# A change to a kernel

A Trainium2 kernel in Tile for eight cores. Each change is traced through the code before it is run; then its result is given, and at the end why.

## The reference

~~~python
import numpy as np
import jax
import jax.numpy as jnp
def _softmax(x, axis=-1):
    return jax.nn.softmax(x, axis=axis)
def _gelu(x):
    return jax.nn.gelu(x, approximate=True)
def _silu(x):
    return jax.nn.silu(x)
def _sigmoid(x):
    return jax.nn.sigmoid(x)
def _layernorm(x, axis=-1, eps=1e-05):
    m = jnp.mean(x, axis=axis, keepdims=True)
    v = jnp.var(x, axis=axis, keepdims=True)
    return (x - m) / jnp.sqrt(v + eps)
def _scatter_add(tgt, idx, src, axis=0):
    return tgt.at[idx].add(src)
def _segment_sum(src, seg, n):
    return jax.ops.segment_sum(src, seg, n)
kernel_name = 'mk_adj_resnorm_d2_adj_r2_9cea06'
def setup_float32(seed: int=0):
    np.random.seed(seed)
    _w = jnp.asarray
    def _rec_inputs():
        import jax
        import jax.numpy as jnp
        _gk = jax.random.key(0)
        x = -9.806e-05 + 1 * jax.random.normal(jax.random.fold_in(_gk, 1), (4096, 128), jnp.float32)
        _w = (1.0 + jnp.arange(4096, dtype=jnp.float32)) ** (-0.5)
        _w = _w / _w.mean()
        _pij = jnp.clip(0.000976562 * _w[:, None] * _w[None, :], 0.0, 1.0)
        _a = jax.random.uniform(jax.random.fold_in(_gk, 2), (4096, 4096)) < _pij
        _a = jnp.logical_or(_a, jnp.eye(4096, dtype=bool))
        _af = _a.astype(jnp.float32)
        _af = _af * jax.random.uniform(jax.random.fold_in(_gk, 3), (4096, 4096), jnp.float32, 0.05, 1)
        adj = _af
        return (x, adj)
    x, adj = _rec_inputs()
    def _L0_gnn_setup():
        import jax, jax.numpy as jnp
        import numpy as np
        def _lap_mul(A, x):
            d = 1.0 / jnp.sqrt(jnp.sum(A, axis=-1))
            return d[:, None] * (A @ (d[:, None] * x))
        key = jax.random.key(0)
        k1, k2, k3, k4, k5, k6 = jax.random.split(key, 6)
        N, D_IN, D_OUT = (2048, 128, 128)
        x = jax.random.normal(k1, (N, D_IN), dtype=jnp.float32)
        A = jax.random.uniform(k2, (N, N), dtype=jnp.float32)
        s1 = 1.0 / np.sqrt(D_IN)
        W1 = jax.random.uniform(k3, (D_IN, D_OUT), minval=-s1, maxval=s1, dtype=jnp.float32)
        b1 = jax.random.uniform(k4, (D_OUT,), minval=-s1, maxval=s1, dtype=jnp.float32)
        W2 = jax.random.uniform(k5, (D_IN, D_OUT), minval=-s1, maxval=s1, dtype=jnp.float32)
        b2 = jax.random.uniform(k6, (D_OUT,), minval=-s1, maxval=s1, dtype=jnp.float32)
        return {'x': x, 'A': A, 'W1': W1, 'b1': b1, 'W2': W2, 'b2': b2, 'sigma': 1, 'k': 4}
    _L0_gnn_all = _L0_gnn_setup()
    _L0_gnn_in = {k: v for k, v in _L0_gnn_all.items() if k in ('W1', 'b1', 'W2', 'b2')}
    del _L0_gnn_all
    def _L1_gnn_setup():
        import jax, jax.numpy as jnp
        import numpy as np
        N = 4096
        D = 128
        key = jax.random.key(0)
        kx, ka, kw1, kw2 = jax.random.split(key, 4)
        x = jax.random.normal(kx, (N, D), dtype=jnp.float32)
        A = jax.random.uniform(ka, (N, N), dtype=jnp.float32)
        s = 0.05
        W1 = jax.random.normal(kw1, (D, D), dtype=jnp.float32) * s
        b1 = jnp.zeros((D,), dtype=jnp.float32)
        W2 = jax.random.normal(kw2, (D, D), dtype=jnp.float32) * s
        b2 = jnp.zeros((D,), dtype=jnp.float32)
        return {'x': x, 'A': A, 'W1': W1, 'b1': b1, 'W2': W2, 'b2': b2}
    _L1_gnn_all = _L1_gnn_setup()
    _L1_gnn_in = {k: v for k, v in _L1_gnn_all.items() if k in ('W1', 'b1', 'W2', 'b2')}
    del _L1_gnn_all
    return {'x': x, 'adj': adj, 'L0_gnn_W1': _L0_gnn_in['W1'], 'L0_gnn_b1': _L0_gnn_in['b1'], 'L0_gnn_W2': _L0_gnn_in['W2'], 'L0_gnn_b2': _L0_gnn_in['b2'], 'L1_gnn_W1': _L1_gnn_in['W1'], 'L1_gnn_b1': _L1_gnn_in['b1'], 'L1_gnn_W2': _L1_gnn_in['W2'], 'L1_gnn_b2': _L1_gnn_in['b2']}
def reference_float32(x, adj, L0_gnn_W1, L0_gnn_b1, L0_gnn_W2, L0_gnn_b2, L1_gnn_W1, L1_gnn_b1, L1_gnn_W2, L1_gnn_b2):
    import jax
    import jax.numpy as jnp
    def _L0_gnn_ref(x, A, W1, b1, W2, b2, sigma, k):
        import jax, jax.numpy as jnp
        import numpy as np
        def _lap_mul(A, x):
            d = 1.0 / jnp.sqrt(jnp.sum(A, axis=-1))
            return d[:, None] * (A @ (d[:, None] * x))
        z = _lap_mul(A, x) @ W1 + b1
        z = jax.nn.leaky_relu(z, negative_slope=0.1)
        sq = jnp.sum(z * z, axis=-1)
        d2 = sq[:, None] + sq[None, :] - 2.0 * (z @ z.T)
        d2 = jnp.maximum(d2, 0.0)
        S = jnp.sqrt(d2 + 1e-10)
        S = jnp.exp(-S / (2.0 * sigma))
        order = jnp.argsort(-S, axis=-1)
        ranks = jnp.argsort(order, axis=-1)
        S = jnp.where(ranks < k, S, 0.0)
        A2 = S + A
        out = _lap_mul(A2, x) @ W2 + b2
        return out
    def _L1_gnn_ref(x, A, W1, b1, W2, b2):
        import jax, jax.numpy as jnp
        import numpy as np
        N = 4096
        D = 128
        h = jax.nn.relu(jnp.matmul(A, jnp.matmul(x, W1)) + b1)
        h = jax.nn.relu(jnp.matmul(A, jnp.matmul(h, W2)) + b2)
        return h
    x = _layernorm(x + _L0_gnn_ref(x, adj, L0_gnn_W1, L0_gnn_b1, L0_gnn_W2, L0_gnn_b2, 1, 4), axis=-1)
    x = _layernorm(x + _L1_gnn_ref(x, adj, L1_gnn_W1, L1_gnn_b1, L1_gnn_W2, L1_gnn_b2), axis=-1)
    return x
_drawn_inputs = setup_float32
def setup_float32(seed=0):
    import zlib
    import numpy as np
    out = dict(_drawn_inputs(seed))
    spreads = {'L1_gnn_b1': (0.0, 0.1), 'L1_gnn_b2': (0.0, 0.1)}
    factors = {}
    for name, (base, spread) in spreads.items():
        noise = np.random.default_rng([zlib.crc32(name.encode()), seed]).standard_normal(out[name].shape)
        drawn = base * np.exp(spread * noise) if base else spread * noise
        out[name] = jnp.asarray(drawn.astype(out[name].dtype))
    for name, factor in factors.items():
        out[name] = (out[name] * factor).astype(out[name].dtype)
    return out
def setup_inputs():
    return {k: jnp.asarray(v).astype(jnp.bfloat16) for k, v in setup_float32(0).items()}
def reference(**inputs):
    out = reference_float32(**{k: v.astype(jnp.float32) for k, v in inputs.items()})
    return jax.tree.map(lambda v: v.astype(jnp.bfloat16), out)
~~~

## The kernel

This version passes the check below.

~~~python
from concourse import mybir, bass
F32 = mybir.dt.float32
BF = mybir.dt.bfloat16
F16 = mybir.dt.float16
I32 = mybir.dt.int32
U32 = mybir.dt.uint32
ACTF = mybir.ActivationFunctionType
ALU = mybir.AluOpType
AX = mybir.AxisListType
BETA = 2.0 ** -10
def input_shard_spec():
    s = (("core_a", "core_b", "hbm"), None)
    return {"x": s, "adj": s}
def kernel(tc, ins, outs):
    nc = tc.nc
    out = outs[0]
    te, ve, se, ge = nc.tensor, nc.vector, nc.scalar, nc.gpsimd
    with tc.sbuf_pool(name="sb", bufs=1) as sb, tc.psum_pool(name="ps", bufs=1) as pp, tc.tile_pool(
        name="dr", bufs=1, space=bass.MemoryType.DRAM
    ) as dr:
        A = sb.tile([128, 3, 4096], BF, name="A")
        AT = sb.tile([128, 8, 4, 512], BF, name="AT")
        xs = sb.tile([128, 4, 128], BF, name="xs")
        wts = {k: sb.tile([128, 128], BF, name=k) for k in ("L0_gnn_W1", "L0_gnn_W2", "L1_gnn_W1", "L1_gnn_W2")}
        Y1 = sb.tile([128, 4, 8, 128], F16, name="Y1")
        Z = sb.tile([128, 4, 8, 128], F16, name="Z")
        R = sb.tile([128, 8, 4, 128], BF, name="R")
        Y2 = sb.tile([128, 4, 8, 129], BF, name="Y2")
        X1 = sb.tile([128, 4, 8, 128], BF, name="X1")
        H2 = sb.tile([128, 4, 8, 128], BF, name="H2")
        FIN = sb.tile([128, 8, 4, 128], BF, name="FIN")
        T = dr.tile([4096, 128], BF, name="T")
        K = [sb.tile([128, 4120], F32, name="K%d" % i) for i in range(2)]
        with tc.collective(
            replica_groups=[list(range(8))],
            shared_outs=[Y1[:], Z[:], R[:], Y2[:], X1[:], H2[:], FIN[:], T[:]],
            sems=30,
        ) as cc, tc.manual_schedule():
            sems = list(cc.sems)
            def bcast(dst, src, pat, acq=None):
                s = sems.pop(0)
                inc = cc.remote_dma_broadcast_einops(dst, src, remote_sem=s, repeat=pat)
                cc.wait_inc(s, inc, acquire=[dst if acq is None else acq])
            def big(dt=F32, n=1024):
                return pp.tile([128, 1024 if dt == F32 else 2048], dt, name="big", tag="big", bufs=3)
            def misc(dt=F32, n=512):
                return big(dt)
            def acc(dt=F32):
                return pp.tile([128, 512 if dt == F32 else 1024], dt, name="acc", tag="acc", bufs=2)
            xv = ins["x"][:, :].rearrange("(p t) f -> p t f", p=128)
            av = ins["adj"][:, :].rearrange("(p t) j -> p t j", p=128)
            se.preload_act_table_set("natural_log_exp_and_others")
            se.dma_start(out=xs[:], in_=xv)
            brow = {k: sb.tile([1, 128], BF, name=k + "r") for k in ("L0_gnn_b1", "L0_gnn_b2", "L1_gnn_b2")}
            b1c0 = sb.tile([128, 1], BF, name="b1c0")
            for k in ("L0_gnn_W1", "L0_gnn_W2"):
                se.dma_start(out=wts[k][:], in_=ins[k][:, :])
            for k in brow:
                se.dma_start(out=brow[k][:], in_=ins[k][:].unsqueeze(0))
            pieces = [(t, h * 2048, 2048) for t in range(3) for h in range(2)] + [(3, q * 1024, 1024) for q in range(4)]
            def At(t, c0):
                if t == 3:
                    return A[:, 1, c0:c0 + 1024]
                return A[:, t, c0:c0 + 2048]
            def load(eng, *idx):
                for i in idx:
                    t, c0, n = pieces[i]
                    eng.dma_start(out=At(t, c0), in_=av[:, t, c0:c0 + n])
            load(nc.sync, 0, 1, 2, 3, 4)
            def load_rest():
                nc.sync.dma_start(out=b1c0[:], in_=ins["L1_gnn_b1"][:].unsqueeze(1))
                for k in ("L1_gnn_W1", "L1_gnn_W2"):
                    nc.sync.dma_start(out=wts[k][:], in_=ins[k][:, :])
            zero = sb.tile([128, 512], BF, name="zero")
            ve.memset(zero[:], 0.0)
            onesb = sb.tile([128, 128], BF, name="onesb")
            ve.memset(onesb[:], 1.0)
            def warm(n):
                junkp = misc()
                for _ in range(n):
                    te.matmul(junkp[:, 0:512], lhsT=zero[:, 0:128], rhs=zero[:], start=True, stop=True)
            warm(9)
            dif = sb.tile([128, 128], I32, name="dif")
            ge.iota(dif[:], pattern=[[1, 128]], base=0, channel_multiplier=-1)
            idb = sb.tile([128, 128], BF, name="idb")
            ve.tensor_scalar(idb[:], dif[:], 0.0, None, ALU.is_equal)
            idh = sb.tile([128, 128], F16, name="idh")
            ve.tensor_copy(out=idh[:], in_=idb[:])
            negb = sb.tile([128, 128], BF, name="negb")
            ve.memset(negb[:], -1.0)
            ve.memset(R[:], 0.0)
            eps5 = sb.tile([128, 1], F32, name="eps5")
            ve.memset(eps5[:], 1e-5)
            iop = sb.tile([128, 1], I32, name="iop")
            ge.iota(iop[:], pattern=[[0, 1]], base=0, channel_multiplier=1)
            iopf = sb.tile([128, 1], F32, name="iopf")
            ioh = sb.tile([128, 32], I32, name="ioh")
            ge.iota(ioh[:], pattern=[[1, 4], [512, 8]], base=0, channel_multiplier=0)
            iohf = sb.tile([128, 32], F16, name="iohf")
            for i in range(2):
                ge.iota(K[i][:, 0:4096].bitcast(U32), pattern=[[1, 4], [512, 8], [4, 128]], base=0,
                        channel_multiplier=0)
            xT = sb.tile([128, 512], BF, name="xT")
            xw1 = sb.tile([128, 4, 128], F32, name="xw1")
            xw2 = sb.tile([128, 4, 129], BF, name="xw2")
            xb = sb.tile([128, 4, 128], F32, name="xb")
            b1c = sb.tile([128, 1], F32, name="b1c")
            b2k = sb.tile([128, 128], BF, name="b2k")
            def xside1():
                m = misc(BF, 1024)
                for t in range(4):
                    te.transpose(m[:, t * 128:(t + 1) * 128], xs[:, t, :], idb[:])
                ve.tensor_copy(out=xT[:], in_=m[:, 0:512])
            def xside2():
                m = misc()
                for t in range(4):
                    te.matmul(m[:, t * 128:(t + 1) * 128], lhsT=xT[:, t * 128:(t + 1) * 128], rhs=wts["L0_gnn_W1"][:],
                              start=(t == 0), stop=(t == 3), skip_group_check=True)
                ve.tensor_copy(out=xw1[:].rearrange("p t f -> p (t f)"), in_=m[:, 0:512])
            def xside2b():
                m = big()
                for t in range(4):
                    te.matmul(m[:, t * 128:(t + 1) * 128], lhsT=xT[:, t * 128:(t + 1) * 128], rhs=wts["L0_gnn_W2"][:],
                              start=(t == 0), stop=(t == 3), skip_group_check=True)
                return m
            def xside2c(m):
                ve.tensor_copy(out=xw2[:, :, 0:128], in_=m[:, 0:512].rearrange("p (t f) -> p t f", t=4))
                ge.memset(xw2[:, :, 128], 1.0)
            mbs = sb.tile([128, 384], F32, name="mbs")
            def xside3():
                m = misc()
                for i, k in enumerate(("L0_gnn_b1", "L0_gnn_b2", "L1_gnn_b2")):
                    te.matmul(m[:, i * 128:(i + 1) * 128], lhsT=onesb[0:1, :], rhs=brow[k][:], start=(i == 0),
                              stop=(i == 2), skip_group_check=True)
                return m
            def xside4():
                for t in range(4):
                    ve.tensor_tensor(xb[:, t, :], mbs[:, 128:256], xs[:, t, :], ALU.add)
                ve.tensor_scalar(b2k[:], mbs[:, 256:384], 1.0 / 128, None, ALU.mult)
                ve.tensor_copy(out=iopf[:], in_=iop[:])
                ve.tensor_scalar(iohf[:], ioh[:], -1792.0, None, ALU.add)
                ve.tensor_copy(out=b1c[:], in_=b1c0[:])
            deg = sb.tile([128, 4], F32, name="deg")
            degp = sb.tile([128, 3, 2], F32, name="degp")
            ld = sb.tile([128, 4], F32, name="ld")
            d = sb.tile([128, 4], F32, name="d")
            y1 = sb.tile([128, 4, 128], F16, name="y1")
            def piece(t, c0, n, mid=None):
                ptt = big(BF, 2048)
                for q in range(n // 128):
                    a, tj = q // 4, q % 4
                    te.transpose(ptt[:, q * 128:(q + 1) * 128], At(t, c0)[:, a * 512 + tj:a * 512 + 512:4], idb[:])
                def evac(eng, a, m):
                    o = AT[:, c0 // 512 + a:c0 // 512 + a + m, :, t * 128:(t + 1) * 128]
                    i = ptt[:, a * 512:(a + m) * 512].rearrange("p (a b c) -> p a b c", a=m, b=4)
                    if eng is se:
                        se.activation(out=o, in_=i, func=ACTF.Copy)
                    else:
                        ve.tensor_copy(out=o, in_=i)
                for a in range(0, n // 512, 2):
                    evac(ve, a, 2)
                    if a == 0 and mid is not None:
                        mid()
            def accum(t, c0, n):
                junk = sb.tile([128, 2048], BF, name="junk", tag="junk", bufs=1)
                se.activation(out=junk[:], in_=At(t, c0), func=ACTF.Copy,
                              accum_out=degp[:, t, c0 // 2048:c0 // 2048 + 1])
            def degree(t):
                if t < 3:
                    se.activation(out=ld[:, t:t + 1], in_=degp[:, t, 0:1], func=ACTF.Ln, bias=degp[:, t, 1:2])
                else:
                    pd = misc()
                    for r in range(8):
                        for tj in range(4):
                            te.matmul(pd[:, 0:1], lhsT=AT[:, r, tj, t * 128:(t + 1) * 128], rhs=onesb[:, 0:1],
                                      start=(r == 0 and tj == 0), stop=(r == 7 and tj == 3))
                    se.activation(out=ld[:, t:t + 1], in_=pd[:, 0:1], func=ACTF.Ln)
                se.activation(out=d[:, t:t + 1], in_=ld[:, t:t + 1], func=ACTF.Exp, scale=-0.5)
                se.activation(out=y1[:, t, :], in_=xw1[:, t, :], func=ACTF.Copy, scale=d[:, t:t + 1])
                bcast(Y1[:, t, :, :], y1[:, t, :], "R p f -> S p R f")
                if t < 3:
                    ge.tensor_tensor(deg[:, t:t + 1], degp[:, t, 0:1], degp[:, t, 1:2], ALU.add)
                else:
                    ve.tensor_copy(out=deg[:, t:t + 1], in_=pd[:, 0:1])
            a1 = [acc(), acc()]
            def reg(a, t):
                return a[t % 2][:, (t // 2) * 128:(t // 2 + 1) * 128]
            def lap(a, Y, t, tj, start=False, stop=False, rs=range(8)):
                for r in rs:
                    te.matmul(a(t), lhsT=AT[:, r, tj, t * 128:(t + 1) * 128],
                              rhs=Y[:, tj, r, 0:128], start=start and r == 0, stop=stop and r == 7,
                              skip_group_check=True)
            def lap1(t, tj, rs=range(8)):
                lap(lambda t: reg(a1, t), Y1, t, tj, start=(tj == 0 and t < 2), stop=(tj == 3), rs=rs)
            xside1()
            accum(*pieces[0])
            accum(*pieces[1])
            piece(*pieces[0], mid=xside2)
            degree(0)
            load(se, 5)
            piece(*pieces[1])
            accum(*pieces[2])
            piece(*pieces[2])
            accum(*pieces[3])
            mb = xside3()
            piece(*pieces[3])
            ve.tensor_copy(out=mbs[:], in_=mb[:, 0:384])
            load(nc.sync, 6, 7, 8, 9)
            load_rest()
            degree(1)
            accum(*pieces[4])
            piece(*pieces[4])
            lap1(0, 0)
            lap1(1, 0)
            m2 = xside2b()
            xside2c(m2)
            accum(*pieces[5])
            piece(*pieces[5])
            degree(2)
            piece(*pieces[6])
            lap1(2, 0)
            piece(*pieces[7])
            lap1(0, 1)
            piece(*pieces[8])
            lap1(1, 1)
            piece(*pieces[9])
            lap1(2, 1)
            degree(3)
            lap1(3, 0)
            lap1(3, 1)
            bcast(T[:, :].rearrange("(r p t) f -> r p t f", r=8, t=4), xw2[:, :, 0:128], "R p t f -> S R p t f", T[:, :])
            xside4()
            for t in range(4):
                lap1(t, 2)
            zv = sb.tile([128, 4, 128], F32, name="zv")
            zn = sb.tile([128, 4, 128], F16, name="zn")
            zT = sb.tile([128, 4, 128], F16, name="zT")
            z2 = sb.tile([128, 4, 128], F16, name="z2")
            sq = sb.tile([128, 4], F32, name="sq")
            hm = sb.tile([128, 4, 3], BF, name="hm")
            r1 = sb.tile([128, 4], F32, name="r1")
            rT = sb.tile([3, 4, 128], BF, name="rT")
            cs = sb.tile([128, 4], F32, name="cs")
            al = sb.tile([128, 4], F32, name="al")
            nb = sb.tile([128, 4], F32, name="nb")
            ncs = sb.tile([128, 4], F32, name="ncs")
            def z_v(t):
                c = slice(t, t + 1)
                ve.scalar_tensor_tensor(zv[:, t, :], reg(a1, t), d[:, c], mbs[:, 0:128], ALU.mult, ALU.add)
            def z_n(t):
                ve.scalar_tensor_tensor(zn[:, t, :], zv[:, t, :], 0.1, zv[:, t, :], ALU.mult, ALU.max)
                junk = sb.tile([128, 128], F32, name="zsq", tag="zsq", bufs=2)
                se.activation(out=junk[:], in_=zn[:, t, :], func=ACTF.Square, accum_out=sq[:, t:t + 1])
            def z_t(t):
                zp[t] = acc(F16) if t == 3 else misc(F16)
                te.transpose(zp[t][:, 0:128], zn[:, t, :], idh[:])
            def sq_split(a, b, i, eng=ve):
                c = slice(a, b)
                if i == 0:
                    eng.tensor_copy(out=hm[:, c, 0], in_=sq[:, c])
                elif i == 1:
                    eng.tensor_tensor(r1[:, c], sq[:, c], hm[:, c, 0], ALU.subtract)
                elif i == 2:
                    eng.tensor_copy(out=hm[:, c, 1], in_=r1[:, c])
                else:
                    eng.tensor_tensor(hm[:, c, 2], r1[:, c], hm[:, c, 1], ALU.subtract)
            def sq_t(t):
                pr = acc(BF) if t > 1 else misc(BF)
                te.transpose(pr[0:3, 0:128], hm[:, t, :], idb[:])
                return pr
            def sq_send(t, pr):
                ve.tensor_copy(out=rT[:, t, :], in_=pr[0:3, 0:128])
                bcast(R[0:3, :, t, :], rT[:, t, :], "R p c -> S p R c")
            def key_scale(a, b, i):
                c = slice(a, b)
                if i == 0:
                    ve.tensor_scalar(cs[:, c], sq[:, c], mu[:], 1e-18, ALU.add, ALU.add)
                    ge.tensor_scalar(ncs[:, c], cs[:, c], -1.0, None, ALU.mult)
                elif i == 1:
                    ve.reciprocal(al[:, c], cs[:, c])
                elif i == 2:
                    ve.scalar_tensor_tensor(nb[:, c], al[:, c], -1.0, sq[:, c], ALU.mult, ALU.mult)
                else:
                    ve.tensor_scalar(nb[:, c], nb[:, c], -BETA, None, ALU.add)
            zp = {}
            mu = sb.tile([128, 1], F32, name="mu")
            mj = sb.tile([128, 4], F32, name="mj")
            def z_e(t):
                if t == 3:
                    ve.tensor_copy(out=zT[:, t, :], in_=zp[t][:, 0:128])
                    ve.tensor_scalar(z2[:, t, :], zp[t][:, 0:128], 2.0, None, ALU.mult)
                    return
                se.activation(out=zT[:, t, :], in_=zp[t][:, 0:128], func=ACTF.Copy)
                se.activation(out=z2[:, t, :], in_=zp[t][:, 0:128], func=ACTF.Copy, scale=2.0)
            def z_b(t):
                bcast(Z[:, t, :, :], zT[:, t, :], "R p c -> S p R c")
            def warm_big(n):
                j = big()
                for _ in range(n):
                    te.matmul(j[:, 0:512], lhsT=zero[:, 0:128], rhs=zero[:], start=True, stop=True)
            def sp(t, *ii):
                for i in ii:
                    sq_split(t, t + 1, i)
            def sp(t, *ii):
                for i in ii:
                    sq_split(t, t + 1, i)
            lap1(0, 3)
            z_v(0)
            lap1(1, 3)
            z_n(0)
            z_v(1)
            lap1(2, 3, range(4))
            z_t(0)
            z_e(0)
            z_b(0)
            lap1(2, 3, range(4, 8))
            z_n(1)
            sp(0, 0, 1, 2, 3)
            lap1(3, 3, range(4))
            z_t(1)
            z_e(1)
            z_v(2)
            lap1(3, 3, range(4, 8))
            pr = sq_t(0)
            pm = big()
            te.matmul(pm[:, 0:1], lhsT=onesb[:], rhs=hm[:, 0:1, 0], start=True, stop=True)
            se.activation(out=mu[:], in_=pm[:, 0:1], func=ACTF.Copy, scale=1.0 / (128 * 16))
            for i in range(3):
                sq_split(1, 2, i, ge)
            sq_send(0, pr)
            z_b(1)
            sq_split(1, 2, 3, ge)
            warm_big(1)
            z_n(2)
            key_scale(0, 1, 0)
            z_t(2)
            z_e(2)
            z_v(3)
            key_scale(0, 1, 1)
            z_n(3)
            def z_mid0():
                pr = sq_t(1)
                key_scale(0, 1, 2)
                sq_send(1, pr)
                z_b(2)
                key_scale(0, 1, 3)
                sp(2, 0)
            def z_mid1():
                z_t(3)
                sp(2, 1, 2, 3)
                z_e(3)
                for i in range(4):
                    sq_split(3, 4, i, ge)
            def z_mid2():
                pr = sq_t(2)
                sq_send(2, pr)
                z_b(3)
            xg = A[:, 0, 0:2048].rearrange("p (a b c) -> p a b c", a=4, b=4)
            oh = A[:, 0, 2048:4096].rearrange("p (a b c) -> p a b c", a=4, b=4)
            eh = sb.tile([128, 16, 32], F32, name="eh")
            d2 = sb.tile([128, 4], F32, name="d2")
            S = sb.tile([128, 4, 4], F32, name="S")
            y2 = sb.tile([128, 4, 129], BF, name="y2")
            vv, v8 = {}, {}
            lab = sb.tile([128, 16], U32, name="lab")
            lp = sb.tile([128, 16], U32, name="lp")
            lh = sb.tile([128, 16], U32, name="lh")
            lpf = sb.tile([128, 16], BF, name="lpf")
            lhf = sb.tile([128, 16], F16, name="lhf")
            s1 = sb.tile([128, 4, 4], F32, name="s1")
            ls = sb.tile([128, 4, 4], F32, name="ls")
            sr = sb.tile([128, 4, 4], F32, name="sr")
            ss = sb.tile([128, 4], F32, name="ss")
            l2 = sb.tile([128, 4], F32, name="l2")
            def gram(t, tj, mid=None):
                k16 = K[t % 2][:].bitcast(F16)
                g = big()
                for e in range(2):
                    te.matmul(g[:, e * 512:(e + 1) * 512], lhsT=z2[:, t, :],
                              rhs=Z[:, tj, 4 * e:4 * e + 4, :].rearrange("p a b -> p (a b)"), start=True, stop=False)
                if mid is not None:
                    mid()
                for e in range(2):
                    te.matmul(g[:, e * 512:(e + 1) * 512], lhsT=negb[:], rhs=R[:, 4 * e:4 * e + 4, tj, :], start=False,
                              stop=True)
                se.activation(out=k16[:, tj * 2048 + 1:(tj + 1) * 2048:2], in_=g[:], func=ACTF.Identity,
                              bias=nb[:, t:t + 1], scale=al[:, t:t + 1])
            def gmax(t, tj):
                k = K[t % 2]
                if tj < 3:
                    ve.max(out=k[:, 4096 + 8 * tj:4104 + 8 * tj], in_=k[:, tj * 1024:(tj + 1) * 1024])
                else:
                    v8[t] = sb.tile([128, 8], F32, name="v8", tag="v8", bufs=2)
                    ve.max(out=v8[t][:], in_=k[:, 3072:4120])
            nhalf = sb.tile([128, 4], F32, name="nhalf")
            ge.memset(nhalf[:], -0.5)
            def post_lab(t):
                ve.tensor_scalar(lab[:, 4 * t:4 * t + 4], v8[t][:].bitcast(U32)[:, 0:4], 0xFFF, None, ALU.bitwise_and)
            def post_s(t, eng):
                eng.tensor_scalar(s1[:, t, :], v8[t][:].bitcast(F16)[:, 1:8:2], BETA, ncs[:, t:t + 1], ALU.add, ALU.mult)
                eng.tensor_scalar(s1[:, t, :], s1[:, t, :], 0.0, 1e-10, ALU.max, ALU.add)
            def dsum(t):
                ge.tensor_tensor(l2[:, t:t + 1], ss[:, t:t + 1], deg[:, t:t + 1], ALU.add)
                ge.tensor_tensor(d2[:, t:t + 1], l2[:, t:t + 1], nhalf[:, 0:1], ALU.pow)
            def gather(t, ks=range(4)):
                for k in ks:
                    ge.indirect_dma_start(out=xg[:, t, k, :], out_offset=None, in_=T[:, :],
                                          in_offset=bass.IndirectOffsetOnAxis(ap=lab[:, 4 * t + k:4 * t + k + 1], axis=0))
            def pa(t, i):
                c = slice(t, t + 1)
                if i == 0:
                    se.activation(out=ls[:, t, :], in_=s1[:, t, :], func=ACTF.Ln)
                elif i == 1:
                    se.activation(out=sr[:, t, :], in_=ls[:, t, :], func=ACTF.Exp, scale=0.5)
                elif i == 2:
                    se.activation(out=S[:, t, :], in_=sr[:, t, :], func=ACTF.Exp, scale=-0.5, accum_out=ss[:, c])
                elif i == 3:
                    se.activation(out=l2[:, c], in_=ss[:, c], func=ACTF.Ln, bias=deg[:, c])
                elif i == 4:
                    se.activation(out=d2[:, c], in_=l2[:, c], func=ACTF.Exp, scale=-0.5)
            def send_y2(t, eng):
                if eng is se:
                    se.activation(out=y2[:, t, :], in_=xw2[:, t, :], func=ACTF.Copy, scale=d2[:, t:t + 1])
                else:
                    eng.tensor_scalar(y2[:, t, :], xw2[:, t, :], d2[:, t:t + 1], None, ALU.mult)
                bcast(Y2[:, t, :, :], y2[:, t, :], "R p f -> S p R f")
            a2 = [acc(), acc()]
            todo2 = [(tj, t, r) for tj in range(3) for t in range(4) for r in range(8)]
            def lap2(n):
                for tj, t, r in todo2[:n]:
                    te.matmul(reg(a2, t), lhsT=AT[:, r, tj, t * 128:(t + 1) * 128], rhs=Y2[:, tj, r, 0:128],
                              start=(tj == 0 and r == 0 and t < 2), stop=False, skip_group_check=True)
                del todo2[:n]
            seq = [(0, 0), (0, 1), (0, 2), (1, 0), (0, 3), (1, 1), (1, 2), (2, 0), (1, 3), (2, 1), (2, 2), (3, 0),
                   (2, 3), (3, 1), (3, 2), (3, 3)]
            for t, c in seq:
                if (t, c) == (0, 0):
                    gram(0, 0, z_mid0)
                    z_mid1()
                    gram(0, 1, z_mid2)
                    pr = sq_t(3)
                    key_scale(1, 4, 0)
                    key_scale(1, 4, 1)
                elif (t, c) != (0, 1):
                    gram(t, c)
                gmax(t, c)
                if (t, c) == (0, 0):
                    sq_send(3, pr)
                    key_scale(1, 4, 2)
                    key_scale(1, 4, 3)
                if t and c == 0:
                    if t > 1:
                        pa(t - 2, 1)
                if c == 2 and t:
                    pa(t - 1, 0)
                    if t == 3:
                        lap2(6)
                if t < 3 and c == 3:
                    if t:
                        pa(t - 1, 2)
                        dsum(t - 1)
                    post_s(t, ge)
                    if t:
                        gather(t - 1, range(3, 4))
                if t and c == 1:
                    post_lab(t - 1)
                    gather(t - 1, range(3))
                    if t > 1:
                        send_y2(t - 2, ve)
                    if t == 3:
                        lap2(3)
            for i in range(1, 5):
                pa(2, i)
            gather(2, range(3, 4))
            ve.tensor_scalar(s1[:, 3, :], v8[3][:].bitcast(F16)[:, 1:8:2], BETA, ncs[:, 3:4], ALU.add, ALU.mult)
            send_y2(2, ve)
            ve.tensor_scalar(s1[:, 3, :], s1[:, 3, :], 0.0, 1e-10, ALU.max, ALU.add)
            post_lab(3)
            for i in range(5):
                pa(3, i)
            se.preload_act_table_set("abs_reciprocal_sqrt_and_small")
            lap2(47)
            ve.tensor_scalar(lp[:], lab[:], 2, 127, ALU.logical_shift_right, ALU.bitwise_and)
            ve.tensor_scalar(lh[:], lab[:], 0xE03, None, ALU.bitwise_and)
            ve.tensor_copy(out=lpf[:], in_=lp[:])
            ve.tensor_scalar(lhf[:], lh[:], -1792.0, None, ALU.add)
            def one_hot(t):
                m = misc(BF, 1024)
                for k in range(4):
                    te.transpose(m[:, k * 128:(k + 1) * 128], lpf[:, 4 * t + k:4 * t + k + 1].broadcast_to([128, 128]),
                                 idb[:])
                ve.tensor_scalar(oh[:, t, :, :].rearrange("p k i -> p (k i)"), m[:, 0:512], iopf[:], None, ALU.is_equal)
            one_hot(0)
            lap2(8)
            send_y2(3, ve)
            gather(3)
            one_hot(1)
            one_hot(2)
            lap2(4)
            one_hot(3)
            lap2(12)
            ve.tensor_tensor(eh[:], iohf[:].unsqueeze(1).broadcast_to([128, 16, 32]),
                             lhf[:].unsqueeze(2).broadcast_to([128, 16, 32]), ALU.is_equal)
            wm = sb.tile([128, 16, 32], F32, name="wm")
            w = sb.tile([128, 16], F32, name="w")
            ml = [misc(), misc()]
            for q in range(16):
                te.matmul(ml[q // 8][:, q % 8 * 32:(q % 8 + 1) * 32], lhsT=oh[:, q // 4, q % 4, :], rhs=Y2[:, :, :, 128],
                          start=(q % 8 == 0), stop=(q % 8 == 7), skip_group_check=True)
            dws = A[:, 1, 0:2048].rearrange("p (a b) -> p a b", a=16)
            rt = sb.tile([128, 4, 128], F32, name="rt")
            x1 = sb.tile([128, 4, 128], BF, name="x1")
            x1f = sb.tile([128, 4, 128], F32, name="x1f")
            st = sb.tile([128, 4, 6], F32, name="st")
            mv = sb.tile([128, 4, 2], F32, name="mv")
            rstd = sb.tile([128, 4], F32, name="rstd")
            def w_q(*qs):
                for q in qs:
                    ve.tensor_tensor_reduce(out=wm[:, q, :], in0=ml[q // 8][:, q % 8 * 32:(q % 8 + 1) * 32],
                                            in1=eh[:, q, :], scale=S[:, q // 4, q % 4:q % 4 + 1], scalar=0.0,
                                            op0=ALU.mult, op1=ALU.add, accum_out=w[:, q:q + 1])
            def w_d(q, eng):
                if eng is se:
                    se.activation(out=dws[:, q, :], in_=idb[:], func=ACTF.Copy, scale=w[:, q:q + 1])
                else:
                    eng.tensor_scalar(dws[:, q, :], idb[:], w[:, q:q + 1], None, ALU.mult)
            def mmj(t):
                for r in range(8):
                    te.matmul(reg(a2, t), lhsT=AT[:, r, 3, t * 128:(t + 1) * 128], rhs=Y2[:, 3, r, 0:128],
                              start=False, stop=False, skip_group_check=True)
            def mm2(t):
                for k in range(4):
                    te.matmul(reg(a2, t), lhsT=dws[:, 4 * t + k, :], rhs=xg[:, t, k, :], start=False,
                              stop=(t > 1 and k == 3), skip_group_check=True)
            def ln_r(t):
                ve.scalar_tensor_tensor(rt[:, t, :], reg(a2, t), d2[:, t:t + 1], xb[:, t, :], ALU.mult, ALU.add)
            def ln_s(t):
                ve.bn_stats(st[:, t, :], rt[:, t, :])
            def ln_g(t):
                ve.bn_aggr(mv[:, t, :], st[:, t, :])
                se.activation(out=rstd[:, t:t + 1], in_=mv[:, t, 1:2], func=ACTF.Abs_reciprocal_sqrt, bias=eps5[:])
            def ln_b(t):
                ve.tensor_scalar(x1[:, t, :], rt[:, t, :], mv[:, t, 0:1], rstd[:, t:t + 1], ALU.subtract, ALU.mult)
                bcast(X1[:, t, :, :], x1[:, t, :], "R p f -> S p R f")
            mmj(0)
            mmj(1)
            lap2(8)
            w_q(0, 1, 2, 3)
            w_d(0, ve)
            w_d(3, se)
            w_d(1, ve)
            w_d(2, ve)
            mm2(0)
            w_q(4, 5, 6, 7)
            w_d(4, ve)
            w_d(6, se)
            w_d(7, se)
            w_d(5, ve)
            ln_r(0)
            mm2(1)
            w_q(8)
            ln_s(0)
            w_q(9)
            ln_g(0)
            w_q(10)
            ln_r(1)
            ln_b(0)
            w_q(11)
            ln_s(1)
            w_d(8, ve)
            ln_g(1)
            w_d(10, se)
            w_d(11, se)
            w_d(9, ve)
            lap2(8)
            mmj(2)
            mmj(3)
            mm2(2)
            ln_b(1)
            w_q(12, 13, 14, 15)
            w_d(14, se)
            w_d(15, se)
            w_d(12, ve)
            ln_r(2)
            w_d(13, ve)
            a3 = {1: big(), 0: big()}
            def lapT(a, Y, t, tj):
                for r in range(8):
                    te.matmul(a[t][:, 0:128], lhsT=Y[:, tj, r, :],
                              rhs=AT[:, r, tj, t * 128:(t + 1) * 128], start=(tj == 0 and r == 0), stop=(tj == 3 and r == 7),
                              skip_group_check=True)
            lapT(a3, X1, 0, 0)
            mm2(3)
            ln_s(2)
            ln_g(2)
            ln_b(2)
            ln_r(3)
            ln_s(3)
            lapT(a3, X1, 1, 0)
            ln_g(3)
            ln_b(3)
            for t in range(4):
                ve.tensor_scalar(x1f[:, t, :], rt[:, t, :], mv[:, t, 0:1], rstd[:, t:t + 1], ALU.subtract, ALU.mult)
            a3[2], a3[3] = acc(), acc()
            a3b = sb.tile([128, 512], BF, name="a3b")
            hT = sb.tile([128, 512], BF, name="hT")
            h2 = sb.tile([128, 4, 128], BF, name="h2")
            ph = big()
            ph1, ph2 = ph[:, 0:512], a3[0][:, 512:1024]
            def h_a(t):
                c = slice(t * 128, (t + 1) * 128)
                ve.tensor_copy(out=a3b[:, c], in_=a3[t][:, 0:128])
            def h_b(t):
                c = slice(t * 128, (t + 1) * 128)
                te.matmul(ph1[:, c], lhsT=wts["L1_gnn_W1"][:], rhs=a3b[:, c], start=(t == 0), stop=(t == 3),
                          skip_group_check=True)
                se.activation(out=hT[:, c], in_=ph1[:, c], func=ACTF.Relu, bias=b1c[:])
            def h_c(t):
                c = slice(t * 128, (t + 1) * 128)
                te.matmul(ph2[:, c], lhsT=hT[:, c], rhs=wts["L1_gnn_W2"][:], start=(t == 0), stop=(t == 3),
                          skip_group_check=True)
                ve.tensor_copy(out=h2[:, t, :], in_=ph2[:, c])
                bcast(H2[:, t, :, :], h2[:, t, :], "R p f -> S p R f")
            for tj in range(3):
                for t in range(3):
                    if tj or t == 2:
                        lapT(a3, X1, t, tj)
            lapT(a3, X1, 0, 3)
            h_a(0)
            lapT(a3, X1, 1, 3)
            h_a(1)
            h_b(0)
            lapT(a3, X1, 2, 3)
            h_a(2)
            h_c(0)
            h_b(1)
            lapT(a3, X1, 3, 0)
            h_c(1)
            h_b(2)
            lapT(a3, X1, 3, 1)
            h_c(2)
            lapT(a3, X1, 3, 2)
            lapT(a3, X1, 3, 3)
            h_a(3)
            a4 = [big(), acc(), acc(), big()]
            def lap4(t, tj):
                if tj == 0:
                    te.matmul(a4[t][:, 0:128], lhsT=onesb[:], rhs=b2k[:], start=True, stop=False,
                              skip_group_check=True)
                lap(lambda t: a4[t][:, 0:128], H2, t, tj, stop=(tj == 3))
            ro = sb.tile([128, 4, 128], F32, name="ro")
            fo = sb.tile([128, 4, 128], BF, name="fo")
            st2 = sb.tile([128, 4, 6], F32, name="st2")
            mv2 = sb.tile([128, 4, 2], F32, name="mv2")
            rstd2 = sb.tile([128, 4], F32, name="rstd2")
            ov = out[:, :].rearrange("(r p t) f -> p r t f", r=8, t=4)
            def fin_r(t):
                ve.scalar_tensor_tensor(ro[:, t, :], a4[t][:, 0:128], 0.0, x1f[:, t, :], ALU.max, ALU.add)
            def fin_s(t):
                ve.bn_stats(st2[:, t, :], ro[:, t, :])
            def fin_g(t):
                ve.bn_aggr(mv2[:, t, :], st2[:, t, :])
                se.activation(out=rstd2[:, t:t + 1], in_=mv2[:, t, 1:2], func=ACTF.Abs_reciprocal_sqrt, bias=eps5[:])
            def fin_f(t):
                ve.tensor_scalar(fo[:, t, :], ro[:, t, :], mv2[:, t, 0:1], rstd2[:, t:t + 1], ALU.subtract, ALU.mult)
            def fin_send(t, n):
                bcast(FIN[:, :, t:t + n, :], fo[:, t:t + n, :], "R p t f -> S p R t f")
            def fin_out(t):
                nc.sync.dma_start(out=ov[:, :, t:t + 2, :], in_=FIN[:, :, t:t + 2, :])
            lap4(0, 0)
            h_b(3)
            lap4(1, 0)
            h_c(3)
            for tj in range(1, 3):
                for t in range(2):
                    lap4(t, tj)
            lap4(0, 3)
            fin_r(0)
            fin_s(0)
            fin_g(0)
            lap4(1, 3)
            fin_r(1)
            fin_s(1)
            fin_g(1)
            fin_f(0)
            fin_send(0, 1)
            fin_f(1)
            fin_send(1, 1)
            fin_out(0)
            for t in range(2, 4):
                for tj in range(4):
                    lap4(t, tj)
                fin_r(t)
                fin_s(t)
                fin_g(t)
                fin_f(t)
                fin_send(t, 1)
            fin_out(2)
~~~

## The check

Each version is built for the chip and then run in the instruction-level simulator with its race detector on. The run must end, and the outputs must be finite and agree with the reference within bounds. A version can fail by a data race, a semaphore race, a deadlock, NaN or inf, wrong values, a read of memory that it has not written, or a refusal by the build. The simulator fills memory that was never written with NaN and refuses most reads of bytes that still belong to an earlier tile. Tile gives a tile its slot at its first write; tiles of one tag take their slots in the order in which the code first writes them, while other ready work may be reordered; a deadlock over slots is found when the kernel is built.

## Change 1, to the kernel above

~~~diff
--- before.py
+++ after.py
@@ -425,12 +425,31 @@
                     eng.tensor_scalar(y2[:, t, :], xw2[:, t, :], d2[:, t:t + 1], None, ALU.mult)
                 bcast(Y2[:, t, :, :], y2[:, t, :], "R p f -> S p R f")
             a2 = [acc(), acc()]
-            todo2 = [(tj, t, r) for tj in range(3) for t in range(4) for r in range(8)]
+            todo2 = [(tj, t, r) for tj in range(3) for t in (0, 1, 3, 2) for r in range(8)]
             def lap2(n):
                 for tj, t, r in todo2[:n]:
                     te.matmul(reg(a2, t), lhsT=AT[:, r, tj, t * 128:(t + 1) * 128], rhs=Y2[:, tj, r, 0:128],
                               start=(tj == 0 and r == 0 and t < 2), stop=False, skip_group_check=True)
                 del todo2[:n]
+            def idx(a, b, *ii):
+                c = slice(4 * a, 4 * b)
+                for i in ii:
+                    if i == 0:
+                        ve.tensor_scalar(lp[:, c], lab[:, c], 2, 127, ALU.logical_shift_right, ALU.bitwise_and)
+                    elif i == 1:
+                        ve.tensor_copy(out=lpf[:, c], in_=lp[:, c])
+                    elif i == 2:
+                        ve.tensor_scalar(lh[:, c], lab[:, c], 0xE03, None, ALU.bitwise_and)
+                    else:
+                        ve.tensor_scalar(lhf[:, c], lh[:, c], -1792.0, None, ALU.add)
+            def oh_t(t):
+                m = misc(BF, 1024)
+                for k in range(4):
+                    te.transpose(m[:, k * 128:(k + 1) * 128], lpf[:, 4 * t + k:4 * t + k + 1].broadcast_to([128, 128]),
+                                 idb[:])
+                return m
+            def oh_e(t, m):
+                ve.tensor_scalar(oh[:, t, :, :].rearrange("p k i -> p (k i)"), m[:, 0:512], iopf[:], None, ALU.is_equal)
             seq = [(0, 0), (0, 1), (0, 2), (1, 0), (0, 3), (1, 1), (1, 2), (2, 0), (1, 3), (2, 1), (2, 2), (3, 0),
                    (2, 3), (3, 1), (3, 2), (3, 3)]
             for t, c in seq:
@@ -443,6 +462,10 @@
                     key_scale(1, 4, 1)
                 elif (t, c) != (0, 1):
                     gram(t, c)
+                if (t, c) == (3, 3):
+                    idx(0, 3, 0, 1)
+                    lap2(23)
+                    om = [oh_t(0)]
                 gmax(t, c)
                 if (t, c) == (0, 0):
                     sq_send(3, pr)
@@ -479,34 +502,35 @@
             for i in range(5):
                 pa(3, i)
             se.preload_act_table_set("abs_reciprocal_sqrt_and_small")
-            lap2(47)
-            ve.tensor_scalar(lp[:], lab[:], 2, 127, ALU.logical_shift_right, ALU.bitwise_and)
-            ve.tensor_scalar(lh[:], lab[:], 0xE03, None, ALU.bitwise_and)
-            ve.tensor_copy(out=lpf[:], in_=lp[:])
-            ve.tensor_scalar(lhf[:], lh[:], -1792.0, None, ALU.add)
-            def one_hot(t):
-                m = misc(BF, 1024)
-                for k in range(4):
-                    te.transpose(m[:, k * 128:(k + 1) * 128], lpf[:, 4 * t + k:4 * t + k + 1].broadcast_to([128, 128]),
-                                 idb[:])
-                ve.tensor_scalar(oh[:, t, :, :].rearrange("p k i -> p (k i)"), m[:, 0:512], iopf[:], None, ALU.is_equal)
-            one_hot(0)
-            lap2(8)
+            lap2(12)
+            om.append(oh_t(1))
+            lap2(6)
+            om.append(oh_t(2))
+            lap2(6)
+            idx(3, 4, 0)
+            idx(0, 3, 2)
+            idx(3, 4, 1, 2)
+            oh_e(0, om[0])
+            oh_e(1, om[1])
+            om.append(oh_t(3))
             send_y2(3, ve)
             gather(3)
-            one_hot(1)
-            one_hot(2)
-            lap2(4)
-            one_hot(3)
-            lap2(12)
+            lap2(8)
+            oh_e(2, om[2])
+            oh_e(3, om[3])
+            lap2(16)
+            idx(0, 4, 3)
             ve.tensor_tensor(eh[:], iohf[:].unsqueeze(1).broadcast_to([128, 16, 32]),
                              lhf[:].unsqueeze(2).broadcast_to([128, 16, 32]), ALU.is_equal)
             wm = sb.tile([128, 16, 32], F32, name="wm")
+            w0 = sb.tile([128, 8], F32, name="w0")
             w = sb.tile([128, 16], F32, name="w")
             ml = [misc(), misc()]
-            for q in range(16):
-                te.matmul(ml[q // 8][:, q % 8 * 32:(q % 8 + 1) * 32], lhsT=oh[:, q // 4, q % 4, :], rhs=Y2[:, :, :, 128],
-                          start=(q % 8 == 0), stop=(q % 8 == 7), skip_group_check=True)
+            def look(h):
+                for q in range(8 * h, 8 * h + 8):
+                    te.matmul(ml[h][:, q % 8 * 32:(q % 8 + 1) * 32], lhsT=oh[:, q // 4, q % 4, :], rhs=Y2[:, :, :, 128],
+                              start=(q % 8 == 0), stop=(q % 8 == 7), skip_group_check=True)
+            look(0)
             dws = A[:, 1, 0:2048].rearrange("p (a b) -> p a b", a=16)
             rt = sb.tile([128, 4, 128], F32, name="rt")
             x1 = sb.tile([128, 4, 128], BF, name="x1")
@@ -546,43 +570,45 @@
             mmj(1)
             lap2(8)
             w_q(0, 1, 2, 3)
+            look(1)
+            mmj(0)
+            mmj(1)
+            w_d(1, se)
+            w_d(3, se)
             w_d(0, ve)
-            w_d(3, se)
-            w_d(1, ve)
             w_d(2, ve)
             mm2(0)
             w_q(4, 5, 6, 7)
-            w_d(4, ve)
+            w_d(4, se)
+            w_d(5, se)
             w_d(6, se)
-            w_d(7, se)
-            w_d(5, ve)
             ln_r(0)
+            w_d(7, ve)
+            lap2(8)
             mm2(1)
-            w_q(8)
             ln_s(0)
-            w_q(9)
             ln_g(0)
-            w_q(10)
+            ve.tensor_tensor(wm[:, 8:16, :], ml[1][:, 0:256].rearrange("p (a b) -> p a b", a=8), eh[:, 8:16, :], ALU.mult)
+            ln_b(0)
             ln_r(1)
-            ln_b(0)
-            w_q(11)
+            ve.tensor_reduce(w0[:], wm[:, 8:16, :], AX.X, ALU.add)
             ln_s(1)
-            w_d(8, ve)
+            ve.tensor_tensor(w[:, 8:16], w0[:], S[:, 2:4, :].rearrange("p a b -> p (a b)"), ALU.mult)
             ln_g(1)
-            w_d(10, se)
-            w_d(11, se)
-            w_d(9, ve)
             lap2(8)
             mmj(2)
             mmj(3)
+            w_d(10, se)
+            w_d(11, se)
+            w_d(8, ve)
+            w_d(9, ve)
             mm2(2)
             ln_b(1)
-            w_q(12, 13, 14, 15)
             w_d(14, se)
             w_d(15, se)
             w_d(12, ve)
+            w_d(13, ve)
             ln_r(2)
-            w_d(13, ve)
             a3 = {1: big(), 0: big()}
             def lapT(a, Y, t, tj):
                 for r in range(8):
~~~

### Trace

1. The hunks in order.
   - `todo2`: the t order becomes 0, 1, 3, 2. Bank users are a2[0] and a2[1] (tag "acc").
   - New helpers `idx`, `oh_t` and `oh_e`, touching lp, lpf, lh, lhf, oh and tag "big".
   - In the loop at (3,3): `idx(0, 3, 0, 1)`, `lap2(23)`, `om = [oh_t(0)]`.
   - After the loop: `lap2(47)`, the four lp/lh/lpf/lhf operations and `one_hot` go; pieces of idx, oh_t, oh_e and lap2 replace them. w0 is added and `look(h)` fills ml[0], then ml[1].
   - Tail: `look(1)`, a further `mmj(0)`, `mmj(1)`, moved `w_d` calls, a further `lap2(8)`, and `w_q(8..15)` replaced by a tensor_tensor, a tensor_reduce and a multiply.

2. Does `todo2` still run exactly 96 items? Calls in order: 6 and 3 are unchanged (which of them runs first does not affect the sum), giving 9. Then 23 gives 32, 12 gives 44, 6 gives 50, 6 gives 56, 8 gives 64, 16 gives 80, the retained `lap2(8)` gives 88, the added one gives 96. The retained `lap2(8)` before `mmj(2)` slices an empty list and issues nothing. Items 80–87 are (2,3,r) and 88–95 are (2,2,r). Every triple runs once.

3. Does the new order break an accumulation? Starts occur at tj=0, r=0 for t=0 (a2[0]) and t=1 (a2[1]). t=3 comes later in a2[1], and t=2 later in a2[0], both with start off. The Trainium skill's PSUM page says a start clears the bank's bits and a later matmul without it overwrites where the bit is clear. No start follows a sibling's data, so this holds.

4. Is Y2 sent before lap2 reads it? By (3,3) the count reaches 32, which is only tj=0, sent at (2,1). `lap2(12)` begins tj=1, sent at (3,1). tj=2 begins at item 64, in `lap2(16)`, after `send_y2(2, ve)`. mmj reads tj=3 after `send_y2(3, ve)`. Each read follows its send and its wait_inc.

5. Are the index bytes written first? `idx(0, 3, 0, 1)` reads lab[:, 0:12]; `post_lab(2)` ran at (3,1). Columns 12:16 come from `post_lab(3)` before `idx(3, 4, 0)`, and lpf 12:16 from `idx(3, 4, 1, 2)` before `oh_t(3)`. lh is written as 0:12 and 12:16 before `idx(0, 4, 3)` fills all lhf. eh follows. iopf was filled in `xside4`. All sources are present.

6. Can tag "big" (3 slots) lock up? First writes run: gram(3,3), om0, om1, om2, om3, ml0, ml1, a3[0], a3[1]. om0 to om2 take the slots of the grams before and including (3,3), whose ScalarE evacuations do not depend on om. om3 needs om0's slot; `oh_e(0, om[0])` stands on VectorE before the om3 transposes, and needs only om0. ml0 needs om1's release by `oh_e(1)`, ml1 needs om2's by `oh_e(2)`, both earlier in the code. a3[0] needs om3's, released by `oh_e(3)`; a3[1] needs ml0's, whose last reader is `w_q(7)`. No cycle appears.

7. Is the replacement for w_q(8..15) equal? `ml[1][:, 0:256]` is viewed [128,8,32], times eh[:, 8:16, :] into wm, reduced on X to w0 [128,8], times S[:, 2:4, :] as [128,8] into w[:, 8:16]. The old form scaled by S and summed, the same number. One input is PSUM, one SBUF, which VectorE allows. `w_d(8..15)` comes after the multiply. All fp32. `look(1)` writes ml[1] before the tensor_tensor. `w_q(4..7)` reads ml[0], complete since `look(0)`.

8. Is a2[0] read by `ln_r(0)` at a complete time, and does a later write interfere? `lap2(8)` number 12 in the list, (2,2), touches columns 128:256 of the same bank after `ln_r(0)` or beside it: it stands after `ln_r(0)` in the code, so the same tile's access dependency orders the two. t=2 then gets (2,2), mmj(2), mm2(2), and is read by `ln_r(2)` afterwards.

9. How often does mmj run per t? The tail hunk starts at old line 546, new line 570, with the context lines `mmj(1)`, `lap2(8)`, `w_q(0, 1, 2, 3)`. The preceding hunk ends at old 512, new 536, so 33 lines between are untouched on both sides. Counting from `x1f` through `ln_b` gives 32 lines, and the 33rd is `mmj(0)`. Both original calls therefore remain. After w_q the diff adds `mmj(0)` and `mmj(1)` once more.

10. Does the second pass accumulate? `mmj` has `start=False, stop=False` into `reg(a2, t)`, with lhsT AT[:, r, 3, ...] and rhs Y2[:, 3, r, 0:128]. Columns 0:128 of a2[0] and a2[1] had their bits set by lap2. The PSUM page states that a matmul without the clearing flag adds where the bit is set. Between the two passes nothing clears. First trip r=0 and last r=7 each add the same product again, so t=0 and t=1 receive the tj=3 share of A @ (d2·xW2) twice. t=2 and t=3 receive it once.

11. Is the effect visible? `ln_r(0)` and `ln_r(1)` come after both passes, since they follow mm2 on the same tile. Half the rows (t=0,1) carry an extra quarter of the neighbour sum. A row has about 4w neighbours with mean weight near 0.5, so roughly one extra neighbour, weight about 0.2 after normalising by d, times a feature of size about 0.6: an error near 0.1 on values of order one, far above bf16 rounding. Layer norm does not remove it, x1f feeds the second residual directly, and X1 spreads it through adj. The result stays finite.

12. Weighing: slots, index sources, Y2 arrivals and lap2 counts hold. The doubled mmj(0) and mmj(1) is certain on every schedule and gives finite, wrong rows for t=0 and t=1. The forecast is a mismatch with the reference; the only doubt is how wide the unprinted bounds are.

Verdict before the run: it gives wrong values (chance of passing: 5 in 100).

### Result

The version gave wrong values.

~~~text
AssertionError: relative error 4.135408e-02 > 2e-2
assert 0.04135407504492661 < 0.02
~~~

## Trying a fix

Steps 9 and 10 found it: the pair mmj(0), mmj(1) added after look(1) repeats the retained pair, so t=0 and t=1 count tj=3 twice. That explains the relative error of 4.135408e-02 against the limit 2e-2. Each t needs one pass; dropping the added pair supplies it.

~~~diff
--- before.py
+++ after.py
@@ -572,6 +572,4 @@
             w_q(0, 1, 2, 3)
             look(1)
-            mmj(0)
-            mmj(1)
             w_d(1, se)
             w_d(3, se)
~~~

Each t now gets 24 lap2 products, 8 mmj products and 4 mm2 products. The retained pair still follows send_y2(3, ve) and precedes mm2(0) and mm2(1). No tile, semaphore or slot order changes. The remaining risk is a smaller value error hidden by the doubled sum; the reordered lap2 and the split lookup for columns 8:16 recount correctly, so a pass is likely. Chance of passing: 94 in 100.

The patched version passed the check.

The pass confirms that one tj=3 pass per t brings the values within the bound; the patched version was not run on a chip. The patch cures the fault and adds no order. It gives up only the new place of the pair behind `look(1)`. Dropping the retained `mmj(0)`, `mmj(1)` in front of `w_q(0, 1, 2, 3)` would remove the repeat too. No run tested the other hunks alone.

## Why change 1 failed

The rule that decides the case comes from the Trainium skill's PSUM page: a matmul without the start flag adds where the written bit is set. `lap2` had set those bits, and no start to either bank comes between the passes. Before the change, only the single pair of calls protected the sum: `mmj` ran once per t. A chip would be harmed too, since the accumulation rule is the hardware's; no chip run is shown.

The trace in hindsight. The forecast before the first run was right, and steps 9 and 10 decided it. Recounting gives 32 lines from `x1f` through `ln_b`, and 9, 32, 44, 50, 56, 64, 80, 88, 96 for `lap2`. Step 11's error near 0.1 is an estimate for affected rows, not a figure that any run prints; the message settles the doubt about the bound. The pass of the patched version supports the slot, index and Y2 arguments in the simulator.

To carry over. When a change moves accumulating matmuls that have no start flag, count the calls per region in the whole resulting file, including lines between hunks, because an old call left behind adds its product again.
